# A change to a kernel

A Trainium2 kernel in raw Bass. Each change is traced through the code before it is run; then its result is given, and at the end why.

## The inputs

From the reference program:

~~~python
kernel_name = 'mk_flamingo_gated_d4_seqx_r8_1d4021'
~~~

The reference program's inputs, by name, type and shape:

~~~text
x: float32 [8, 256, 128]
ctx_1024: float32 [8, 256, 128]
mask_BxS2_if0: int32 [8, 256]
g_xattn: float32 [4]
g_ffn: float32 [4]
L0_ffn_ew: float32 [6, 3]
L0_ffn_act_w: float32 [6]
L0_ffn_We: float32 [20, 128, 128]
L0_ffn_be: float32 [20, 128]
L0_ffn_Wq: float32 [6, 128, 128]
L0_ffn_Wk: float32 [6, 128, 128]
L0_ffn_Wv: float32 [6, 128, 128]
L0_ffn_Wo: float32 [6, 128, 128]
L0_ffn_ln_g: float32 [128]
L0_ffn_ln_b: float32 [128]
L1_xattn_ln_gamma: float32 [128]
L1_xattn_ln_beta: float32 [128]
L1_xattn_w_q: float32 [128, 1024]
L1_xattn_w_kv: float32 [128, 2048]
L1_xattn_w_out: float32 [1024, 128]
L1_xattn_b_out: float32 [128]
L1_xattn_gate: float32 [1]
L1_ffn_clip_x: float32 [1]
L1_ffn_clip_down: float32 [1]
L1_ffn_w_gate: float32 [352, 128]
L1_ffn_w_up: float32 [352, 128]
L1_ffn_w_down: float32 [128, 352]
L2_xattn_W: float32 [128, 128]
L2_xattn_b: float32 [128]
L2_ffn_w1: float32 [512, 128]
L2_ffn_b1: float32 [512]
L2_ffn_w2: float32 [128, 512]
L2_ffn_b2: float32 [128]
L3_xattn_Wq: float32 [128, 128]
L3_xattn_bq: float32 [128]
L3_xattn_Wk: float32 [128, 128]
L3_xattn_bk: float32 [128]
L3_xattn_Wv: float32 [128, 128]
L3_xattn_bv: float32 [128]
L3_xattn_Wo: float32 [128, 128]
L3_xattn_bo: float32 [128]
L3_ffn_r1_w: float32 [64, 134]
L3_ffn_r1_b: float32 [64]
L3_ffn_r2_w: float32 [32, 64]
L3_ffn_w_up: float32 [32, 512, 128]
L3_ffn_w_down: float32 [32, 128, 256]
L3_ffn_a_up: float32 [16, 256, 128]
L3_ffn_a_down: float32 [16, 128, 128]
~~~

## The kernel

This version passes the check below. Parts that the changes do not touch are left out, as marked.

~~~python
from contextlib import ExitStack
import numpy as np
import concourse.bass as bass
from concourse import mybir
from concourse.alu_op_type import AluOpType as ALU
F32 = mybir.dt.float32
BF16 = mybir.dt.bfloat16
F32R = mybir.dt.float32r
U32 = mybir.dt.uint32
I32 = mybir.dt.int32
ACT = mybir.ActivationFunctionType
AX = mybir.AxisListType.X
RMAX = bass.bass_isa.ReduceOp.max
ds = bass.ds
P = 128
B, S, D = 8, 256, 128
NT = B * S // P
MASKED = -1.0e30
ROUND = 12582912.0
SLOT, PAD, TOP = 64, 3, 63
WARM = 10
class Flow:
    def __init__(self, name, dh, causal, units, node=False, padded=False):
        self.name, self.dh, self.causal, self.units = name, dh, causal, units
        self.node, self.padded = node, padded
        self.H = D // dh
        self.blocks = self.H // 2
        self.half = self.blocks // 2
        self.step = SLOT // dh
        self.pairs, self.outs = self.H // 2, self.H // 8
        self.copies = 6 + padded
        self.ring = 4 if node else 3
        self.turns = (5, 6, 7) if node else (5,)
        self.scale = float(dh) ** -0.5
# ... lines 35 to 106 left out
def flamingo(nc, T, out):
    with ExitStack() as ctx:
# ... lines 109 to 111 left out
        def sem(name):
            if name not in sems:
                sems[name] = ctx.enter_context(nc.semaphore(name))
            return sems[name]
        banks = ctx.enter_context(nc.psum_tensor("bank", [P, 8, 512], F32))
        bank = [banks[:, i, :] for i in range(8)]
        bank16 = [b.bitcast(BF16) for b in bank]
        ident = sb("ident", [P, P])
        identb = sb("identb", [P, P], BF16)
# ... lines 121 to 123 left out
        ones = sb("ones", [P, P])
        gates = sb("gates", [P, 8])
        X = sb("X", [P, NT, D])
        Qf = sb("Qf", [P, NT, D])
# ... lines 128 to 130 left out
        O = sb("O", [P, NT, D])
# ... lines 132 to 166 left out
        full = {"A": sem("full_act"), "D": sem("full_dve")}
        evac = {"A": sem("evac_act"), "D": sem("evac_dve")}
# ... lines 169 to 176 left out
        class Seat:
            def __init__(self, eng, chain=None):
                self.eng, self.chain = eng, chain
                self.links = 0
                self.barriers = 0
                self.uses = []
                self.emptied = {"A": 0, "D": 0}
                self.n = {}
            def count(self, name, k=1):
                self.n[name] = self.n.get(name, 0) + k
                return self.n[name]
            def link(self, ins):
                self.links += 1
                ins.then_inc(self.chain, 1)
                self.eng.wait_ge(self.chain, self.links)
            def barrier(self):
                self.barriers += 1
                self.eng.drain().then_inc(stage_done, 1)
                self.eng.wait_ge(stage_done, 5 * self.barriers)
            def settle(self):
                for who in "AD":
                    if self.emptied[who]:
                        self.eng.wait_ge(evac[who], self.emptied[who])
            def follow(self):
                for who in "AD":
                    past = [c for w, c in self.uses[:-3] if w == who]
                    if past:
                        self.eng.wait_ge(evac[who], past[-1])
# ... lines 205 to 209 left out
            def fill(self, who):
                j = self.next_bank(who)
                if j >= 8:
                    w, c = self.uses[j - 8]
                    self.eng.wait_ge(evac[w], c)
                return j % 8
            def take(self, who, me):
                j = self.next_bank(who)
                if who != me:
                    return None
                self.eng.wait_ge(full[me], self.emptied[me])
                return j % 8
        def rstd_dve(v, var, n, eps, scale):
# ... lines 223 to 225 left out
            d.drain().then_inc(ln_ask, 1)
            d.wait_ge(ln_answer, v.count("ln"))
# ... lines 228 to 233 left out
        def rstd_act(a, n):
            a.eng.wait_ge(ln_ask, a.count("ln"))
            a.eng.activation(st2[:, 0:n], st2[:, 0:n], ACT.Sqrt).then_inc(ln_answer, 1)
        def bc(ap, shape):
            return ap.to_broadcast(shape)
# ... lines 239 to 299 left out
        def flow_pool(g, L, base):
            e = g.eng
            for kind, u, j in L.events():
                if kind == "C":
                    if u >= 2:
                        e.wait_ge(L.stk_full, u - 1)
                    for k, src in enumerate((Qf, Kf)):
                        for t in range(2):
                            e.tensor_copy(L.permuted(L.order[:, u % 2, k, t, :], out=True),
                                          L.permuted(src[:, 2 * u + t, :])).then_inc(L.parts_in, 1)
# ... lines 310 to 320 left out
                elif kind == "S" and L.node:
# ... lines 322 to 326 left out
                    for k in range(2):
                        node = nodes[:, NODES[c][k][1], n * S:(n + 1) * S]
                        hi, lo = parts[:, u % 2, k, 0], parts[:, u % 2, k, 1]
                        e.tensor_copy(hi, node).then_inc(L.parts_in, 1)
                        e.wait_ge(L.parts_in, 4 * u + 2 * k + 1)
                        e.tensor_tensor(lo, node, hi.bitcast(F32), ALU.subtract).then_inc(L.parts_in, 1)
        def flow_pe(p, L, base):
# ... lines 334 to 357 left out
            def mask_a(g):
                if g > Pb + 1:
                    pe.wait_ge(max_done, g - 1)
                for t in range(2):
                    o = t * S + t * P
                    for x in range(2):
                        pe.matmul(bank[L.first(g - Pb) + x][:, o:o + P], identb[:, :], cmask[:, 0, :], start=(t == 0), stop=False,
                                  skip_group_check=True)
            for kind, u, j in L.events():
# ... lines 367 to 369 left out
                if kind == "W":
                    b = turning(kind, u, j)
                    pe.wait_ge(wd_in, 2 * u + 2)
                    for k in range(3):
                        e_ = NODES[u][k][0]
                        w = wd[:, k, :] if k < 2 else Wn[:, 2, u, :]
                        pe.matmul(b[:, k * P:(k + 1) * P], WeT[:, e_, :], w, start=True, stop=True,
                                  skip_group_check=True)
                        last = pe.matmul(b[:, 3 * P + k:3 * P + k + 1], w, beT[:, e_:e_ + 1], start=True, stop=True,
                                         skip_group_check=True)
# ... lines 380 to 388 left out
                elif kind == "S":
# ... lines 390 to 393 left out
                    for k in range(2):
                        hi, lo = parts[:, u % 2, k, 0], parts[:, u % 2, k, 1]
# ... lines 396 to 489 left out
        def flow_act(a, L, base):
# ... lines 491 to 493 left out
            for kind, u, j in L.events():
                g = Pb + L.pairs * u + j
                c, n = u // B, u % B
                if kind == "B":
# ... lines 498 to 501 left out
                    act.activation(Pp[:, g % 4, :, 0:w], banks[:, 2:4, 0:w], ACT.Exp,
                                   scale=L.scale).then_inc(exp_done, 1)
# ... lines 504 to 533 left out
                elif kind == "W":
                    b = bank[place[kind, u, j]]
                    act.wait_ge(w_full, u + 1)
                    for k in range(2):
                        last = act.activation(wst[:, u % 2, k, 0, :], b[:, k * P:(k + 1) * P], ACT.Identity,
                                              scale=ew[:, 3 * u + k:3 * u + k + 1])
                    last.then_inc(w_hi, 1)
        def flow_dve(v, L, base):
# ... lines 542 to 544 left out
            for kind, u, j in L.events():
                g = Pb + L.pairs * u + j
                c, n = u // B, u % B
                if kind == "A":
# ... lines 549 to 551 left out
                    A = banks[:, L.first(j):L.first(j) + 2, :]
                    if L.causal:
                        d.tensor_reduce(m[:, :, 0], A[:, :, 0:P], AX, ALU.max)
                        d.tensor_reduce(m[:, :, 1], A[:, :, S:2 * S], AX, ALU.max).then_inc(max_done, 1)
                    else:
                        d.tensor_reduce(m, A.rearrange("p h (t k) -> p h t k", t=2),
                                        AX, ALU.max).then_inc(max_done, 1)
# ... lines 559 to 576 left out
                elif kind == "R":
# ... lines 578 to 583 left out
                    d.reciprocal(R, o[:, :, :, L.dh:L.dh + 1]).then_inc(norm_done, 1)
                    d.wait_ge(norm_done, 2 * q + 1)
                    y = O[:, 2 * n:2 * n + 2, 8 * L.dh * j:8 * L.dh * (j + 1)]
                    d.tensor_tensor(y.rearrange("p t (x d) -> p t x d", d=L.dh), o[:, :, :, 0:L.dh],
                                    bc(R, [P, 2, 8, L.dh]), ALU.mult).then_inc(norm_done, 1)
# ... lines 589 to 603 left out
        def setup_sp(s):
            e = s.eng
            e.dma_start(X[:], x_rows).then_inc(dma_in, 16)
            e.dma_start(ident[:], T["c_ident"]).then_inc(dma_in, 16)
# ... lines 608 to 617 left out
        def setup_dve(v):
            v.eng.wait_ge(dma_in, 16 * v.count("in", N_IN))
# ... lines 620 to 622 left out
        def setup_act(a):
            a.eng.wait_ge(dma_in, 16 * a.count("in", N_IN))
            a.eng.activation(gates[:], gates[:], ACT.Tanh)
            a.barrier()
        def loaded(seat, n):
            seat.eng.wait_ge(dma_in, 16 * seat.count("in", n))
# ... lines 629 to 645 left out
        def l0x_sp(s):
# ... lines 647 to 653 left out
            def rows_out(b):
                e.wait_ge(norm_done, 2 * L0.outs * (b + 1))
                for j in range(2):
                    e.dma_start(T["s_heads"][b, :, j * P:(j + 1) * P, :].rearrange("h r d -> r h d"),
                                O[:, 2 * b + j, :].rearrange("p (h d) -> p h d", d=8)).then_inc(dma_out, 16)
            flow_sp(s, L0, bases[0], rows_out)
            e.wait_ge(dma_out, 16 * s.count("out", 2 * B))
# ... lines 661 to 675 left out
        def l0x_dve(v):
# ... lines 677 to 682 left out
            d.tensor_reduce(st1[:], xs, AX, ALU.add).then_inc(mean_ask, 1)
# ... lines 684 to 686 left out
            d.tensor_reduce(st1[:], sq, AX, ALU.add).then_inc(mean_ask, 1)
# ... lines 688 to 715 left out
        def transposes_pe(p, src, who="ADAD"):
# ... lines 717 to 722 left out
        def cols_pe(p, weight, srcT, who="ADAD"):
# ... lines 724 to 728 left out
        def rows_pe(p, srcT, weight, who="ADAD"):
# ... lines 730 to 737 left out
        def empty(seat, me, put, who="ADAD"):
            for c, w in enumerate(who):
                b = seat.take(w, me)
                if b is not None:
                    put(c, bank[b][:, :]).then_inc(evac[me], 1)
# ... lines 743 to 745 left out
                return seat.eng.copy(o, b) if me == "A" else seat.eng.tensor_copy(o, b)
# ... lines 747 to 758 left out
                return seat.eng.copy(o, i) if me == "A" else seat.eng.tensor_copy(o, i)
# ... lines 760 to 782 left out
        for c in range(6):
            nsrc = min(c + 1, 5)
            src = c - nsrc
# ... lines 786 to 789 left out
        def l0f_sp(s):
# ... lines 791 to 802 left out
            for dst, src in loads:
                e.dma_start(dst, src).then_inc(dma_in, 16)
# ... lines 805 to 923 left out
        def l1x_sp(s):
            e = s.eng
            for dst, src in ((w_q[:], T["L1_xattn_w_q"]), (w_kv[:], T["L1_xattn_w_kv"]),
# ... lines 927 to 931 left out
                e.dma_start(dst, src).then_inc(dma_in, 16)
# ... lines 933 to 954 left out
        def l1x_pe(p):
# ... lines 956 to 960 left out
            for kind, u, j in order1():
                g = 4 * u + j
                b, r = u // 2, u % 2
                if kind == "P":
# ... lines 965 to 969 left out
                    pe.matmul(bank[5][:, S:2 * S], w_kv[:, w], ctxA[:, b * S:(b + 1) * S],
                              start=True, stop=True, skip_group_check=True).then_inc(p_full, 1)
# ... lines 972 to 981 left out
                elif kind == "A":
# ... lines 983 to 985 left out
                    for t in range(2):
                        for x in range(2):
                            y = qk_hi[64 * x:64 * x + 64, r, j]
                            last = pe.matmul(bank[x][:, t * S:(t + 1) * S], y[:, t * P:(t + 1) * P], y[:, S:2 * S],
                                             start=(t == 0), stop=True, skip_group_check=True)
                    last.then_inc(l1_sm, 1)
                elif kind == "N":
# ... lines 993 to 996 left out
                    for t in range(2):
                        last = pe.transpose(bank16[6][:, t * P:(t + 1) * P], NM[:, t], identb[:, :])
                    last.then_inc(nm_full, 1)
                elif kind == "B":
# ... lines 1001 to 1005 left out
                    for t in range(2):
                        k = slice(S + t * P, S + (t + 1) * P)
                        for f in range(4):
                            for x in range(2):
                                rs = slice(64 * x, 64 * x + 64)
                                hi, lo = qk_hi[rs, r, j], qk_lo[rs, r, j]
                                w, m = ((hi[:, k], hi[:, 0:S]), (hi[:, k], lo[:, 0:S]), (lo[:, k], hi[:, 0:S]),
                                        (Esel[rs, 2 * j + x, :], NMT[rs, :]))[f]
                                last = pe.matmul(bank[2 + x][:, t * S:(t + 1) * S], w, m, start=(t == 0 and f == 0),
                                                 stop=(f == 3), skip_group_check=True)
                    last.then_inc(l1_st, 1)
                elif kind == "W":
# ... lines 1018 to 1023 left out
                    for k in range(2):
                        for x in range(2):
                            pe.matmul(y[64 * x:64 * x + 64, 0:S], Vr[:, u % 8, k, 2 * j + x, :],
                                      Pp[:, g % 4, x, k * S:(k + 1) * S], start=(k == 0), stop=(k == 1),
                                      skip_group_check=True)
                    pe.wait_ge(key_sum, g + 1)
                    for x in range(2):
                        last = pe.matmul(y[64 * x:64 * x + 64, S:2 * S], ones[:, 0:64], Psum[:, g % 2, x, :],
                                         start=True, stop=True, skip_group_check=True)
                    last.then_inc(l1_pv, 1)
                elif kind == "E":
# ... lines 1035 to 1037 left out
                    for c in range(8):
                        last = pe.matmul(bank[6][:, 0:S], w_out[:, c, :], AnT[:, u % 2, c, :], start=(c == 0),
                                         stop=(c == 7), skip_group_check=True)
                    last.then_inc(eo_full, 1)
                elif kind == "T":
                    pe.wait_ge(eo_copy, u + 1)
                    for t in range(2):
                        last = pe.transpose(bank[6][:, S + t * P:S + (t + 1) * P], outT[:, t * P:(t + 1) * P],
                                            ident[:, :])
                    last.then_inc(et_full, 1)
            p.barrier()
        def l1x_act(a):
# ... lines 1050 to 1055 left out
            empty(a, "A", put_affine(a, "A", xnT, gb[:, 0:1], gb[:, 1:2]))
            for kind, u, j in order1():
# ... lines 1058 to 1064 left out
                elif kind == "B":
# ... lines 1066 to 1068 left out
                    act.activation(Pp[:, g % 4], banks[:, 2:4, :], ACT.Exp,
                                   scale=float(DH1) ** -0.5).then_inc(l1_exp, 1)
# ... lines 1071 to 1074 left out
        def l1x_dve(v):
            d = v.eng
            ln_dve(v, X, Qf, 1e-5)
            ln_dve(v, Qf, Qf, 1e-5)
            loaded(v, 8)
            v.barrier()
            empty(v, "D", put_affine(v, "D", xnT, gb[:, 0:1], gb[:, 1:2]))
            v.link(d.tensor_tensor(g1[:], g1[:], gates[:, 1:2], ALU.mult))
            v.link(d.tensor_scalar(brow[:], brow[:], g1[:, 0:1], None, ALU.mult))
            v.link(d.tensor_tensor(X[:], X[:], bc(brow[:].unsqueeze(1), [P, NT, D]), ALU.add))
            for kind, u, j in order1():
                g = 4 * u + j
                b, r = u // 2, u % 2
                m = Mx[:, :, 8 * r:8 * r + 8]
                if kind == "P":
                    d.wait_ge(hi_done, g + 1)
                    d.tensor_tensor(qk_lo[:, r, j, :], bank[5], qk_hi[:, r, j, :].bitcast(F32),
                                    ALU.subtract).then_inc(lo_done, 1)
                elif kind == "A":
                    d.wait_ge(l1_sm, g + 1)
                    d.tensor_reduce(m[:, :, 2 * j:2 * j + 2].rearrange("p t h -> p h t"),
                                    banks[:, 0:2, :].rearrange("p h (t k) -> p h t k", t=2),
                                    AX, ALU.max).then_inc(l1_max, 1)
                    if j == 3:
                        d.wait_ge(l1_max, g + 1)
                        if u > 0:
                            d.wait_ge(nm_full, u)
                        top = bc(m.unsqueeze(2), [P, 2, 2, 8])
                        d.tensor_scalar(NMr[:, :, :, 0:8], top, -1.0, None, ALU.mult).then_inc(nm_in, 1)
                        d.wait_ge(nm_in, 3 * u + 1)
                        for x in range(2):
                            d.scalar_tensor_tensor(out=NMr[:, :, x, 8:16], in0=m, scalar=-1.0, in1=NMr[:, :, x, 0:8],
                                                   op0=ALU.mult, op1=ALU.subtract).then_inc(nm_in, 1)
                elif kind == "N":
                    d.wait_ge(nm_full, u + 1)
                    d.tensor_copy(NMT[:], bank16[6][:, 0:S]).then_inc(nm_free, 1)
                elif kind == "G":
                    d.wait_ge(l1_pv, g + 1)
                    if g > 0:
                        d.wait_ge(pair_done, 2 * g)
                    y = bank[4 + 3 * (j % 2)]
                    d.reciprocal(st1[:], y[:, S:2 * S]).then_inc(pair_done, 1)
                    d.wait_ge(pair_done, 2 * g + 1)
                    d.tensor_tensor(AnT[:, b % 2, 4 * r + j, :], y[:, 0:S], st1[:], ALU.mult).then_inc(pair_done, 1)
                elif kind == "T":
                    d.wait_ge(et_full, u + 1)
                    x = X[:, 2 * u:2 * u + 2, :]
                    d.scalar_tensor_tensor(out=x, in0=bank[6][:, S:2 * S].rearrange("p (t c) -> p t c", t=2),
# ... lines 1123 to 1134 stand in the diff
        xqT = sb("xqT", [P, B * S], BF16, scope=s3)
        hT = sb("hT", [P, 4, B * S], scope=s3)
        hq = sb("hq", [P, 4, B * S], BF16, scope=s3)
        gact = sb("gact", [P, 2, 512], scope=s3)
        w1 = sb("w1", [P, 2, 4, D], scope=s3)
        w1q = sb("w1q", [P, 2, 4, D], BF16, scope=s3)
        w1T = sb("w1T", [P, 2, 4, P], BF16, scope=s3)
        w2 = sb("w2", [P, 512], scope=s3)
        w2q = sb("w2q", [P, 512], BF16, scope=s3)
        w2T = sb("w2T", [P, 4, P], BF16, scope=s3)
        sw1 = sb("sw1", [P, 2, 4], scope=s3)
        iw1 = sb("iw1", [P, 2, 4], scope=s3)
        sw2 = sb("sw2", [P, 2], scope=s3)
        b1c = sb("b1c", [P, 4], scope=s3)
        b2c = sb("b2c", [P, 1], scope=s3)
        sx = sb("sx", [P, 4], scope=s3)
        clip = sb("clip", [P, 2], scope=s3)
        most = sb("most", [P, 16], scope=s3)
        top1 = sb("top1", [P, 2], scope=s3)
        diag = sb("diag", [P, 2, P], scope=s3)
# ... lines 1155 to 1170 stand in the diff
            else:
# ... lines 1172 to 1190 stand in the diff
            if Q.gated:
                v.link(d.tensor_scalar(sx[:, 2 * k:2 * k + 1], m, clip[:, k:k + 1], 1.0 / 127.0, ALU.mult, ALU.mult))
# ... lines 1193 to 1256 stand in the diff
            if not Q.gated:
                v.link(d.reciprocal(sw2[:, 1:2], sw2[:, 0:1]))
                v.link(d.tensor_tensor(b2c[:], b2c[:], sw2[:, 1:2], ALU.mult))
# ... lines 1260 to 1369 stand in the diff
        def x_loads(k):
            if k == 2:
                return [(Kf[:], T["ctx_1024"].rearrange("b (t p) c -> p (b t) c", p=P)),
                        (wx[:, 3], T["L2_WT"]), (bx[:, 3], row_bc("L2_xattn_b", D)),
                        (padi[:], T["mask_BxS2_if0"].unsqueeze(0).to_broadcast([16, B, S])),
                        (L2.rowk[:], T["c_rows"])]
            return ([(ctxT[:], T["ctxT"])] + [(wx[:, i], T[f"L3_W{n}T"]) for i, n in enumerate("qkvo")]
                    + [(bx[:, i], row_bc(f"L3_xattn_b{n}", D)) for i, n in enumerate("qkvo")]
                    + [(L3.rowk[:], T["c_rows"])])
        def x_sp(s, k):
            for dst, src in x_loads(k):
                s.eng.dma_start(dst, src).then_inc(dma_in, 16)
            s.count("in", len(x_loads(k)))
            s.barrier()
            flow_sp(s, attentions[k], bases[k])
            s.barrier()
            s.barrier()
        def x_pool(g, k):
            L = attentions[k]
            values_ones(g, L)
            if k == 3:
                g.eng.drain().then_inc(v_blank, 1)
            loaded(g, len(x_loads(k)))
            queries_blank(g, L)
            if k == 2:
                g.link(g.eng.tensor_copy(v_view(L)[:, :, :, 0:L.dh], Kf[:].rearrange("p t (h d) -> p t h d", d=L.dh)))
                g.link(g.eng.tensor_scalar(padr[:], padi[:], 1.0, MASKED, ALU.is_equal, ALU.mult))
            g.barrier()
            flow_pool(g, L, bases[k])
            g.barrier()
            g.barrier()
        def x_pe(p, k):
            loaded(p, len(x_loads(k)))
            if k == 3:
                p.eng.wait_ge(ln_ready, 1)
                transposes_pe(p, lambda t: Qf[:, t, :])
                rows_pe(p, ocol, wx[:, 0], who="DDDD")
                rows_pe(p, ctxT, wx[:, 1], who="DDDD")
                rows_pe(p, ctxT, wx[:, 2], who="DDDD")
# ... lines 1409 to 1411 left out
            transposes_pe(p, lambda t: O[:, t, :])
            rows_pe(p, ocol, wx[:, 3], who="DDDD")
            p.barrier()
        def x_act(a, k):
# ... lines 1416 to 1418 left out
            if k == 3:
                empty(a, "A", put_plain(a, "A", ocol))
                for _ in range(3):
                    empty(a, "A", None, who="DDDD")
# ... lines 1423 to 1425 left out
            empty(a, "A", put_plain(a, "A", ocol))
            empty(a, "A", None, who="DDDD")
            a.barrier()
        ln_ready, v_blank = sem("ln_ready"), sem("v_blank")
        def x_dve(v, k):
            d = v.eng
            L = attentions[k]
            ln_dve(v, X, Qf, 1e-5)
            loaded(v, len(x_loads(k)))
            if k == 3:
                d.drain().then_inc(ln_ready, 1)
                empty(v, "D", put_plain(v, "D", ocol))
                def biased(dst, i):
                    def put(c, b):
                        n = D // L.dh
                        if i == 2:
                            o = v_view(L)[:, 4 * c:4 * c + 4, :, 0:L.dh]
                            r = bx[:, i].rearrange("p (h d) -> p h d", d=L.dh).unsqueeze(1)
                            return d.tensor_tensor(o, b.rearrange("p (t h d) -> p t h d", t=4, d=L.dh),
                                                   bc(r, [P, 4, n, L.dh]), ALU.add)
                        return d.tensor_tensor(dst[:, 4 * c:4 * c + 4, :], b.rearrange("p (t c) -> p t c", t=4),
                                               bc(bx[:, i].unsqueeze(1), [P, 4, D]), ALU.add)
                    return put
                for i, dst in enumerate((Qf, Kf, V)):
                    if i == 2:
                        d.wait_ge(v_blank, 1)
                    empty(v, "D", biased(dst, i), who="DDDD")
            g = gates[:, k:k + 1]
            v.link(d.tensor_scalar(bx[:, 3], bx[:, 3], g, None, ALU.mult))
            v.link(d.tensor_tensor(X[:], X[:], bc(bx[:, 3].unsqueeze(1), [P, NT, D]), ALU.add))
# ... lines 1456 to 1458 left out
            empty(v, "D", put_plain(v, "D", ocol))
            def onto_x(c, b):
                x = X[:, 4 * c:4 * c + 4, :]
                return d.scalar_tensor_tensor(out=x, in0=b.rearrange("p (t c) -> p t c", t=4), scalar=g, in1=x,
                                              op0=ALU.mult, op1=ALU.add)
            empty(v, "D", onto_x, who="DDDD")
# ... lines 1465 to 1530 left out
        def moe_sp(s):
            e = s.eng
            for dst, src in moe_loads():
                e.dma_start(dst, src).then_inc(dma_in, 16)
# ... lines 1535 to 1576 left out
            for c in range(4):
                e.wait_ge(m_x, c + 1)
                e.dma_start(out.rearrange("b (t p) c -> p (b t) c", p=P)[:, 4 * c:4 * c + 4],
                            X[:, 4 * c:4 * c + 4]).then_inc(dma_out, 16)
# ... lines 1581 to 1604 left out
        def moe_pe(p):
# ... lines 1606 to 1642 left out
            def turn(e):
# ... lines 1644 to 1646 left out
                pe.transpose(bank[4][:, 0:CAP], xg[:, e % RING, 0:D], ident[0:CAP, 0:CAP]).then_inc(m_xt_full, 1)
# ... lines 1648 to 1680 left out
        def moe_act(a):
            act = a.eng
            rstd_act(a, NT)
            act.wait_ge(ln_ask, a.count("ln"))
# ... lines 1685 to 1688 left out
            for c, w in enumerate("ADAD"):
                b = a.take(w, "A")
                if b is not None:
                    act.copy(stT[0:7, c * 512:(c + 1) * 512], bank[b][0:7, :]).then_inc(evac["A"], 1)
            for c in range(4):
                b = a.take("A", "A")
                act.activation(hr[:, c * 512:(c + 1) * 512], bank[b][0:HID, :], ACT.Gelu).then_inc(evac["A"], 1)
            a.take("D", "A")
            act.wait_ge(ln_ask, a.count("ln"))
# ... lines 1698 to 1714 left out
            for e in range(E):
# ... lines 1716 to 1720 left out
                act.activation(sil[:, e % 2], bank[5 + e % 2][:, 0:3 * CAP].rearrange("p (k s) -> p k s", k=3),
                               ACT.Silu).then_inc(m_sil, 1)
# ... lines 1723 to 1725 left out
        def moe_dve(v):
# ... lines 1727 to 1735 left out
            d.drain().then_inc(ln_ask, 1)
# ... lines 1737 to 1742 left out
            d.wait_ge(ln_answer, v.count("ln"))
# ... lines 1744 to 1754 left out
            for c, w in enumerate("ADAD"):
                b = v.take(w, "D")
                if b is not None:
                    d.tensor_copy(stT[0:7, c * 512:(c + 1) * 512], bank[b][0:7, :]).then_inc(evac["D"], 1)
# ... lines 1759 to 1765 left out
            d.tensor_tensor(pr[:], lg, bc(m.unsqueeze(2), she), ALU.subtract).then_inc(evac["D"], 1)
            v.settle()
            d.drain().then_inc(ln_ask, 1)
            d.wait_ge(ln_answer, v.count("ln"))
# ... lines 1770 to 1793 left out
            d.tensor_copy(sc[:, 0], bank[b][:, :]).then_inc(evac["D"], 1)
            v.settle()
            def top(values, places, lists):
# ... lines 1797 to 1805 left out
            d.drain().then_inc(m_best, 1)
# ... lines 1807 to 1811 left out
            d.drain().then_inc(m_best, 1)
# ... lines 1813 to 1823 left out
            d.tensor_scalar(spare[:], slot[:, 0], 0.0, dump[:], ALU.is_le, ALU.mult).then_inc(evac["D"], 1)
# ... lines 1825 to 1880 left out
        def finish_sp(s):
            s.eng.wait_ge(dma_out, 16 * s.count("out", 0))
        block = ctx.enter_context(nc.Block())
        @block.sync
        def _(sp):
# ... lines 1886 to 1898 left out
        def _(pool):
# ... lines 1900 to 1911 left out
        def _(dve):
# ... lines 1913 to 1924 left out
        def _(pe):
# ... lines 1926 to 1938 left out
        def _(act):
# ... lines 1940 to 1986 left out
    arrays, T = {}, {}
    for name, a in laid.items():
        arrays[f"in_{name}"] = a
        T[name] = nc.dram_tensor(f"in_{name}", a.shape, _mybir.dt.from_np(a.dtype), kind="ExternalInput").ap()
# ... lines 1991 to 1993 left out
        T[y] = nc.dram_tensor(y, (2 * B * S + 2 * 80, D), F32, kind="Internal").ap()
# ... lines 1995 to 1999 left out
~~~

## The check

Each version is built for the chip and then run in the instruction-level simulator with its race detector on. The run must end, and the outputs must be finite and agree with the reference within bounds. A version can fail by a data race, a semaphore race, a deadlock, NaN or inf, wrong values, a read of memory that it has not written, or a refusal by the build. The simulator fills memory that was never written with NaN and refuses most reads of bytes that still belong to an earlier tile.

## Change 1, to the kernel above

~~~diff
--- before.py
+++ after.py
@@ -1123,12 +1123,12 @@
                                            scalar=g1[:, 0:1], in1=x, op0=ALU.mult, op1=ALU.add).then_inc(eo_free, 1)
             v.barrier()
         class Quant:
-            def __init__(self, gated, fb, names, gate):
-                self.gated, self.fb, self.names, self.gate = gated, fb, names, gate
-                self.F = 4 * fb
+            def __init__(self, i, gated, tiles, names, gate):
+                self.i, self.gated, self.tiles, self.names, self.gate = i, gated, tiles, names, gate
+                self.nk, self.F = len(tiles), sum(tiles)
                 self.nw = 2 if gated else 1
-        QUANTS = [Quant(True, 88, ("L1_ffn_w_gate", "L1_ffn_w_up", "L1_ffn_w_down"), 5),
-                  Quant(False, P, ("L2_ffn_w1", None, "L2_ffn_w2"), 6)]
+        QUANTS = [Quant(0, True, (P, P, 96), ("L1_ffn_w_gate", "L1_ffn_w_up", "L1_ffn_w_down"), 5),
+                  Quant(1, False, (P, P, P, P), ("L2_ffn_w1", None, "L2_ffn_w2"), 6)]
         assert QUANTS[0].F == 352 and QUANTS[1].F == 512
         s3 = ExitStack()
         xq = sb("xq", [P, NT, D], BF16, scope=s3)
@@ -1155,16 +1155,21 @@
         orow = sb("orow", [P, 2, P], scope=s3)
         s3.close()
         all_ask, all_done = sem("all_ask"), sem("all_done")
+        w_scaled, w_quant, x_quant, h_quant = sem("w_scaled"), sem("w_quant"), sem("x_quant"), sem("h_quant")
         def ffn_sp(s, Q, lay):
             e = s.eng
             for dst, src in lay:
                 e.dma_start(dst, src).then_inc(dma_in, 16)
             s.count("in", len(lay))
-            for _ in range(4):
+            for _ in range(2):
                 s.barrier()
         def ffn_loads(Q):
-            fb = Q.fb
-            lay = [(w1[0:fb, i], T[Q.names[i]].rearrange("(k p) d -> p k d", p=fb)) for i in range(Q.nw)]
+            lay = []
+            for i in range(Q.nw):
+                whole = sum(f == P for f in Q.tiles)
+                lay.append((w1[:, i, 0:whole], T[Q.names[i]][0:whole * P].rearrange("(k p) d -> p k d", p=P)))
+                if Q.gated:
+                    lay.append((w1[0:Q.tiles[2], i, 2], T[Q.names[i]][whole * P:Q.F]))
             lay.append((w2[:, 0:Q.F], T[Q.names[2]]))
             if Q.gated:
                 lay += [(clip[:, 0:1], row_bc("L1_ffn_clip_x", 1)), (clip[:, 1:2], row_bc("L1_ffn_clip_down", 1))]
@@ -1172,19 +1177,38 @@
                 lay += [(b1c[:], T["L2_b1"]), (b2c[:], T["L2_ffn_b2"].rearrange("(p a) -> p a", a=1))]
             return lay
         def ffn_pool(g, Q):
+            e = g.eng
             g.count("in", len(ffn_loads(Q)))
-            g.link(g.eng.memset(top1[:, 1:2], 0.0))
+            if Q.gated:
+                last = Q.tiles[2]
+                g.link(e.memset(w1[last:P, :, 2, :], 1.0))
+                g.link(e.memset(hT[last:P, 2, :], 0.0))
+                g.link(e.memset(w2q[:, Q.F:Q.nk * P], 0.0))
+            g.link(e.memset(top1[:, 1:2], 0.0))
             g.barrier()
-            for k in range(2):
-                g.eng.wait_ge(all_ask, g.count("all"))
-                g.eng.partition_all_reduce(top1[:, k:k + 1], top1[:, k:k + 1], P, bass.bass_isa.ReduceOp.max
-                                           ).then_inc(all_done, 1)
-                g.barrier()
+            def everywhere_pool(k):
+                e.wait_ge(all_ask, g.count("all"))
+                e.partition_all_reduce(top1[:, k:k + 1], top1[:, k:k + 1], P, bass.bass_isa.ReduceOp.max
+                                       ).then_inc(all_done, 1)
+            everywhere_pool(0)
+            e.wait_ge(w_scaled, Q.i + 1)
+            W, Wq = w1[:, 0:Q.nw, 0:Q.nk, :], w1q[:, 0:Q.nw, 0:Q.nk, :]
+            for i in range(Q.nw):
+                for k in range(Q.nk):
+                    o = w1[:, i, k, :]
+                    g.link(e.tensor_scalar(o, o, iw1[:, i, k:k + 1], ROUND, ALU.mult, ALU.add))
+            for i in range(Q.nw):
+                g.link(e.tensor_scalar(W[:, i], W[:, i], ROUND, -128.0, ALU.subtract, ALU.max))
+                last = e.tensor_scalar(Wq[:, i], W[:, i], 127.0, None, ALU.min)
+                if i < Q.nw - 1:
+                    g.link(last)
+            last.then_inc(w_quant, 1)
+            o = w2[:, 0:Q.F]
+            g.link(e.tensor_scalar(o, o, sw2[:, 1:2], ROUND, ALU.mult, ALU.add))
+            g.link(e.tensor_scalar(o, o, ROUND, -128.0, ALU.subtract, ALU.max))
+            e.tensor_scalar(w2q[:, 0:Q.F], o, 127.0, None, ALU.min).then_inc(w_quant, 1)
+            everywhere_pool(1)
             g.barrier()
-        def round_clip(v, src, dst, tmp, lo, hi):
-            d = v.eng
-            v.link(d.tensor_scalar(tmp, src, ROUND, ROUND, ALU.add, ALU.subtract))
-            v.link(d.tensor_scalar(dst, tmp, lo, hi, ALU.max, ALU.min))
         def act_scale(v, Q, k):
             d = v.eng
             m = top1[:, k:k + 1]
@@ -1193,64 +1217,66 @@
             else:
                 v.link(d.tensor_scalar(sx[:, 2 * k:2 * k + 1], m, 1e-8, 1.0 / 255.0, ALU.max, ALU.mult))
             v.link(d.reciprocal(sx[:, 2 * k + 1:2 * k + 2], sx[:, 2 * k:2 * k + 1]))
-        def everywhere(v, k):
-            v.eng.drain().then_inc(all_ask, 1)
-            v.eng.wait_ge(all_done, v.count("all"))
         def ffn_dve(v, Q):
             d = v.eng
-            fb, F, nw = Q.fb, Q.F, Q.nw
+            F, nw, nk = Q.F, Q.nw, Q.nk
             lo, hi = (-128.0, 127.0) if Q.gated else (0.0, 255.0)
             top = {"apply_absolute_value": Q.gated}
             ln_dve(v, X, Qf, 1e-5)
             loaded(v, len(ffn_loads(Q)))
             v.barrier()
             v.link(d.tensor_reduce(top1[:, 0:1], flat(Qf), AX, ALU.max, **top))
-            everywhere(v, 0)
+            d.drain().then_inc(all_ask, 1)
+            least = 0.0 if Q.gated else 1e-8
+            Sw, Iw = sw1[:, 0:nw, 0:nk], iw1[:, 0:nw, 0:nk]
+            for i in range(nw):
+                last = d.tensor_reduce(sw1[:, i, 0:nk], w1[:, i, 0:nk], AX, ALU.max, apply_absolute_value=True)
+            v.link(last)
+            v.link(d.tensor_reduce(sw2[:, 0:1], w2[:, 0:F], AX, ALU.max, apply_absolute_value=True))
+            d.tensor_scalar(Sw, Sw, least, 1.0 / 127.0, ALU.max, ALU.mult)
+            v.link(d.tensor_scalar(sw2[:, 0:1], sw2[:, 0:1], least, 1.0 / 127.0, ALU.max, ALU.mult))
+            d.reciprocal(Iw, Sw)
+            v.link(d.reciprocal(sw2[:, 1:2], sw2[:, 0:1]))
+            d.drain().then_inc(w_scaled, 1)
             if Q.gated:
                 v.link(d.tensor_scalar(clip[:], clip[:], 1.0, None, ALU.add))
                 v.link(d.reciprocal(clip[:], clip[:]))
+            d.wait_ge(all_done, v.count("all"))
             act_scale(v, Q, 0)
-            v.link(d.tensor_scalar(O[:], Qf[:], sx[:, 1:2], None, ALU.mult))
-            round_clip(v, O[:], xq[:], O[:], lo, hi)
-            W = w1[0:fb, 0:nw].rearrange("p a k d -> p (a k) d")
-            Sw, Iw = (t[0:fb, 0:nw].rearrange("p a k -> p (a k)") for t in (sw1, iw1))
-            v.link(d.tensor_reduce(Sw, W, AX, ALU.max, apply_absolute_value=True))
-            v.link(d.tensor_scalar(Sw, Sw, 0.0 if Q.gated else 1e-8, 1.0 / 127.0, ALU.max, ALU.mult))
-            v.link(d.reciprocal(Iw, Sw))
-            v.link(d.tensor_tensor(W, W, bc(Iw.unsqueeze(2), [fb, 4 * nw, D]), ALU.mult))
-            round_clip(v, W, w1q[0:fb, 0:nw].rearrange("p a k d -> p (a k) d"), W, -128.0, 127.0)
-            v.link(d.tensor_reduce(sw2[:, 0:1], w2[:, 0:F], AX, ALU.max, apply_absolute_value=True))
-            v.link(d.tensor_scalar(sw2[:, 0:1], sw2[:, 0:1], 0.0 if Q.gated else 1e-8, 1.0 / 127.0, ALU.max, ALU.mult))
-            v.link(d.reciprocal(sw2[:, 1:2], sw2[:, 0:1]))
-            v.link(d.tensor_scalar(w2[:, 0:F], w2[:, 0:F], sw2[:, 1:2], None, ALU.mult))
-            round_clip(v, w2[:, 0:F], w2q[:, 0:F], w2[:, 0:F], -128.0, 127.0)
-            v.link(d.tensor_scalar(Sw, Sw, sx[0:fb, 0:1], None, ALU.mult))
+            for c in range(4):
+                x, o = Qf[:, 4 * c:4 * c + 4], O[:, 4 * c:4 * c + 4]
+                v.link(d.tensor_scalar(o, x, sx[:, 1:2], ROUND, ALU.mult, ALU.add))
+                v.link(d.tensor_scalar(o, o, ROUND, lo, ALU.subtract, ALU.max))
+                d.tensor_scalar(xq[:, 4 * c:4 * c + 4], o, hi, None, ALU.min).then_inc(x_quant, 1)
+            v.link(d.tensor_scalar(Sw, Sw, sx[:, 0:1], None, ALU.mult))
             if not Q.gated:
-                v.link(d.reciprocal(iw1[:, 0], sw1[:, 0]))
-                v.link(d.tensor_tensor(b1c[:], b1c[:], iw1[:, 0], ALU.mult))
+                v.link(d.reciprocal(iw1[:, 1], sw1[:, 0]))
+                v.link(d.tensor_tensor(b1c[:], b1c[:], iw1[:, 1], ALU.mult))
                 v.link(d.tensor_scalar(b1c[:], b1c[:], ROUND, ROUND, ALU.add, ALU.subtract))
                 v.link(d.tensor_tensor(b1c[:], b1c[:], sw1[:, 0], ALU.mult))
-            v.link(d.memset(most[:], 0.0))
-            v.barrier()
+            d.drain().then_inc(x_quant, 1)
             empty(v, "D", ffn_put_t(v, "D", Q), who=FFN_T)
             for c in range(4):
-                for k in range(4):
-                    i = 4 * c + k
-                    o = hT[0:fb, k, c * 512:(c + 1) * 512]
+                for k in range(nk):
+                    i, f = nk * c + k, Q.tiles[k]
+                    o = hT[0:f, k, c * 512:(c + 1) * 512]
                     v.take("A", "D")
                     if Q.gated:
                         b = v.take("D", "D")
                         d.wait_ge(evac["A"], v.emptied["A"])
-                        d.scalar_tensor_tensor(out=o, in0=bank[b][0:fb, :], scalar=sw1[0:fb, 1, k:k + 1],
-                                               in1=gact[0:fb, i % 2, :], op0=ALU.mult,
+                        d.scalar_tensor_tensor(out=o, in0=bank[b][0:f, :], scalar=sw1[0:f, 1, k:k + 1],
+                                               in1=gact[0:f, i % 2, :], op0=ALU.mult,
                                                op1=ALU.mult).then_inc(evac["D"], 1)
-                        d.wait_ge(evac["D"], v.emptied["D"])
-                    else:
-                        d.wait_ge(evac["A"], v.emptied["A"])
-                    last = d.tensor_reduce(most[0:fb, i:i + 1], o, AX, ALU.max, **top)
+                if Q.gated:
+                    d.wait_ge(evac["D"], v.emptied["D"])
+                else:
+                    d.wait_ge(evac["A"], v.emptied["A"])
+                last = d.tensor_reduce(most[:, c:c + 1], hT[:, 0:nk, c * 512:(c + 1) * 512], mybir.AxisListType.XY,
+                                       ALU.max, **top)
             v.link(last)
-            v.link(d.tensor_reduce(top1[:, 1:2], most[:], AX, ALU.max))
-            everywhere(v, 1)
+            v.link(d.tensor_reduce(top1[:, 1:2], most[:, 0:4], AX, ALU.max))
+            d.drain().then_inc(all_ask, 1)
+            d.wait_ge(all_done, v.count("all"))
             act_scale(v, Q, 1)
             g = gates[:, Q.gate:Q.gate + 1]
             v.link(d.tensor_scalar(sw2[:, 0:1], sw2[:, 0:1], sx[:, 2:3], None, ALU.mult))
@@ -1260,110 +1286,116 @@
                 v.link(d.tensor_scalar(b2c[:], b2c[:], ROUND, ROUND, ALU.add, ALU.subtract))
                 v.link(d.tensor_tensor(b2c[:], b2c[:], sw2[:, 0:1], ALU.mult))
                 v.link(d.tensor_scalar(diag[:, 1], ident[:], b2c[:, 0:1], g, ALU.mult, ALU.mult))
-            v.link(d.tensor_scalar(diag[:, 0], ident[:], sw2[:, 0:1], g, ALU.mult, ALU.mult))
-            for k in range(4):
-                h = hT[0:fb, k]
-                v.link(d.tensor_scalar(h, h, sx[0:fb, 3:4], None, ALU.mult))
-                round_clip(v, h, hq[0:fb, k], h, lo, hi)
-            v.barrier()
+            d.tensor_scalar(diag[:, 0], ident[:], sw2[:, 0:1], g, ALU.mult, ALU.mult).then_inc(x_quant, 1)
+            def quantise(c):
+                h, o = hT[:, 0:nk, c * 512:(c + 1) * 512], hq[:, 0:nk, c * 512:(c + 1) * 512]
+                v.link(d.tensor_scalar(h, h, sx[:, 3:4], ROUND, ALU.mult, ALU.add))
+                v.link(d.tensor_scalar(h, h, ROUND, lo, ALU.subtract, ALU.max))
+                d.tensor_scalar(o, h, hi, None, ALU.min).then_inc(h_quant, 1)
             def rows_of(c, b):
                 return d.tensor_copy(orow[:].rearrange("p a c -> p (a c)"), b[:, 0:2 * P])
+            def add_rows(c):
+                b = bank[v.take("D", "D")]
+                t = O[:, 4 * c:4 * c + 4, :]
+                x = X[:, 4 * c:4 * c + 4, :]
+                row = bc(orow[:, 0].unsqueeze(1), [P, 4, D])
+                v.link(d.tensor_tensor(t, b.rearrange("p (t c) -> p t c", c=D), row, ALU.mult))
+                d.tensor_tensor(x, x, t, ALU.add).then_inc(evac["D"], 1)
+            quantise(0)
             empty(v, "D", rows_of, who="D")
             v.settle()
+            quantise(1)
+            add_rows(0)
+            quantise(2)
+            add_rows(1)
+            quantise(3)
             if not Q.gated:
+                v.settle()
                 v.link(d.tensor_tensor(X[:], X[:], bc(orow[:, 1].unsqueeze(1), [P, NT, D]), ALU.add))
+            add_rows(2)
+            add_rows(3)
             v.settle()
-            def add_rows(c, b):
-                t = O[:, 4 * c:4 * c + 4, :]
-                v.link(d.tensor_tensor(t, b.rearrange("p (t c) -> p t c", c=D),
-                                       bc(orow[:, 0].unsqueeze(1), [P, 4, D]), ALU.mult))
-                return d.tensor_tensor(X[:, 4 * c:4 * c + 4, :], X[:, 4 * c:4 * c + 4, :], t, ALU.add)
-            empty(v, "D", add_rows, who="DDDD")
             v.barrier()
         FFN_T = "ADAD"
         def ffn_put_t(seat, me, Q):
-            fb = Q.fb
             cp = seat.eng.copy if me == "A" else seat.eng.tensor_copy
             def put(c, b):
                 b = b.bitcast(BF16)
                 if c < 2:
                     return cp(xqT[:, c * 1024:(c + 1) * 1024], b)
                 if c == 2:
-                    n = 4 * Q.nw * fb
-                    return cp(w1T[:, 0:Q.nw, :, 0:fb].rearrange("p a k f -> p (a k) f"),
-                              b[:, 0:n].rearrange("p (x f) -> p x f", f=fb))
-                return cp(w2T[0:fb].rearrange("p k c -> p (k c)"), b[0:fb, 0:4 * P])
+                    n = Q.nk * Q.nw
+                    return cp(w1T[:].rearrange("p a k f -> p (a k) f")[:, 0:n],
+                              b[:, 0:n * P].rearrange("p (x f) -> p x f", f=P))
+                return cp(w2T[:, 0:Q.nk].rearrange("p k c -> p (k c)"), b[:, 0:Q.nk * P])
             return put
         def ffn_pe(p, Q):
             pe = p.eng
-            fb, nw = Q.fb, Q.nw
+            nw, nk = Q.nw, Q.nk
             p.count("in", len(ffn_loads(Q)))
             p.barrier()
-            p.barrier()
-            p.settle()
             for c, w in enumerate(FFN_T):
                 b = bank16[p.fill(w)]
                 if c < 2:
                     for k in range(8):
+                        if k % 4 == 0:
+                            pe.wait_ge(x_quant, 6 * Q.i + 2 * c + k // 4 + 1)
                         last = pe.transpose(b[:, k * P:(k + 1) * P], xq[:, 8 * c + k, :], identb[:, :])
                 elif c == 2:
-                    for x in range(4 * nw):
-                        last = pe.transpose(b[:, x * fb:(x + 1) * fb], w1q[0:fb, x // 4, x % 4, :],
-                                            identb[0:fb, 0:fb])
+                    pe.wait_ge(w_quant, 2 * Q.i + 1)
+                    for x in range(nk * nw):
+                        last = pe.transpose(b[:, x * P:(x + 1) * P], w1q[:, x // nk, x % nk, :], identb[:, :])
                 else:
-                    for k in range(4):
-                        last = pe.transpose(b[0:fb, k * P:(k + 1) * P], w2q[:, k * fb:(k + 1) * fb], identb[:, :])
+                    pe.wait_ge(w_quant, 2 * Q.i + 2)
+                    for k in range(nk):
+                        last = pe.transpose(b[:, k * P:(k + 1) * P], w2q[:, k * P:(k + 1) * P], identb[:, :])
                 last.then_inc(full[w], 1)
             p.settle()
             for c in range(4):
-                for k in range(4):
+                for k in range(nk):
                     for i, w in enumerate("AD" if Q.gated else "A"):
                         b = bank[p.fill(w)]
-                        pe.matmul(b[0:fb, :], w1T[:, i, k, 0:fb], xqT[:, c * 512:(c + 1) * 512],
+                        wk = w1T[:].rearrange("p a k f -> p (a k) f")[:, i * nk + k, 0:Q.tiles[k]]
+                        pe.matmul(b[0:Q.tiles[k], :], wk, xqT[:, c * 512:(c + 1) * 512],
                                   start=True, stop=True).then_inc(full[w], 1)
-            p.barrier()
-            p.settle()
+            pe.wait_ge(x_quant, 6 * Q.i + 6)
             b = bank[p.fill("D")]
-            for i in range(1 if Q.gated else 2):
-                last = pe.matmul(b[:, i * P:(i + 1) * P], ones[:, :], diag[:, i], start=True, stop=True,
-                                 skip_group_check=True)
-            if Q.gated:
-                last = pe.matmul(b[:, P:2 * P], ones[:, :], diag[:, 0], start=True, stop=True,
+            for i in range(2):
+                last = pe.matmul(b[:, i * P:(i + 1) * P], ones[:, :], diag[:, 0 if Q.gated else i], start=True, stop=True,
                                  skip_group_check=True)
             last.then_inc(full["D"], 1)
             for c in range(4):
+                pe.wait_ge(h_quant, 4 * Q.i + c + 1)
                 b = bank[p.fill("D")]
                 for t in range(4):
-                    for k in range(4):
-                        last = pe.matmul(b[:, t * P:(t + 1) * P], hq[0:fb, k, (4 * c + t) * P:(4 * c + t + 1) * P],
-                                         w2T[0:fb, k, :], start=(k == 0), stop=(k == 3), skip_group_check=True)
+                    for k in range(nk):
+                        f = Q.tiles[k]
+                        last = pe.matmul(b[:, t * P:(t + 1) * P], hq[0:f, k, (4 * c + t) * P:(4 * c + t + 1) * P],
+                                         w2T[0:f, k, :], start=(k == 0), stop=(k == nk - 1), skip_group_check=True)
                 last.then_inc(full["D"], 1)
             p.barrier()
         def ffn_act(a, Q):
             act = a.eng
-            fb = Q.fb
             rstd_act(a, NT)
             loaded(a, len(ffn_loads(Q)))
             if Q.gated:
                 a.link(act.activation(clip[:], clip[:], ACT.Exp, scale=-1.0))
             a.barrier()
-            a.barrier()
             empty(a, "A", ffn_put_t(a, "A", Q), who=FFN_T)
-            a.settle()
+            act.wait_ge(x_quant, 6 * Q.i + 5)
             for c in range(4):
-                for k in range(4):
-                    i = 4 * c + k
+                for k in range(Q.nk):
+                    i, f = Q.nk * c + k, Q.tiles[k]
                     b = a.take("A", "A")
                     if Q.gated:
                         if i >= 2:
                             act.wait_ge(evac["D"], a.emptied["D"] - 1)
-                        act.activation(gact[0:fb, i % 2, :], bank[b][0:fb, :], ACT.Silu,
-                                       scale=sw1[0:fb, 0, k:k + 1]).then_inc(evac["A"], 1)
+                        act.activation(gact[0:f, i % 2, :], bank[b][0:f, :], ACT.Silu,
+                                       scale=sw1[0:f, 0, k:k + 1]).then_inc(evac["A"], 1)
                         a.take("D", "A")
                     else:
                         act.activation(hT[:, k, c * 512:(c + 1) * 512], bank[b][:, :], ACT.Relu,
                                        scale=sw1[:, 0, k:k + 1], bias=b1c[:, k:k + 1]).then_inc(evac["A"], 1)
-            a.barrier()
             for _ in range(5):
                 a.take("D", "A")
             a.barrier()
~~~

### Trace

1. The diff in order.
 - `Quant`: gains `i`, `tiles` and `nk`. The gated tiles are (128,128,96), the plain ones four of 128.
 - Semaphores: `w_scaled`, `w_quant`, `x_quant` and `h_quant` are new. `ffn_sp` has 2 barriers, not 4.
 - `ffn_loads`: `w1` arrives in whole tiles plus a 96-row tail.
 - `ffn_pool`: three new memsets in the gated case, both all-reduces, and quantisation of `w1` and `w2`.
 - `ffn_dve`: weight scales first, `xq` in four chunks, an XY reduce into `most`, and `quantise` interleaved with `add_rows`.
 - `ffn_put_t`, `ffn_pe`, `ffn_act`: new strides (`nk`, P), semaphore waits in place of barriers and of some `settle` calls.

2. Do the barriers still balance? SP runs 2. Pool has one after the memsets and one last. DVE has one after `loaded` and one last. PE has the first and the last. ACT has one after the `Exp` link and one last. All five run 2, so `5 * self.barriers` is met.

3. Are all load counts and bytes right? Gated: per i, rows 0:256 go to `w1[:, i, 0:2]` and rows 256:352 to `w1[0:96, i, 2]`. That is 4 loads, plus `w2` and two clips, 7. Plain: 1+1+2=4. Every seat counts `len(ffn_loads(Q))`. Pool and PE do not wait on `dma_in`, but DVE and ACT do before the first barrier, which Pool and PE pass afterwards.

4. Is the padded tail written before it is read? DVE reduces `w1[:, i, 0:3]` on all 128 partitions. `memset(w1[96:P, :, 2, :], 1.0)` covers both i and is disjoint from the DMA's 0:96. `hT[96:P, 2, :]` is zeroed for the XY reduce and for `quantise`. `w2q[:, 352:384]` is zeroed for the third transpose. Each is linked before the barrier. Slot k=3 of gated `w1` is never read. Padding rows get maximum 1, hence a finite reciprocal, and the matmul takes only columns `0:Q.tiles[k]`.

5. DVE scales: can an unlinked result be read stale? The i=0 reduce precedes the linked i=1 reduce, and VectorE is a strict FIFO by the Trainium skill's PSUM page. `tensor_scalar(Sw…)` is followed by the linked `sw2` scale before `reciprocal(Iw, Sw)`. The `sw2` reciprocal is linked, then `drain` raises `w_scaled` to 1, and to 2 in the second FFN. Pool waits for `Q.i + 1`. No stale read remains.

6. Pool's in-place work: each per-k scale is linked, and so is the subtract/max. In the gated case, for i=0 the min is linked and for i=1 it carries `w_quant`. The `w2` chain links its first two steps, and its min carries the second increment. PE waits 1, 2 and then 3, 4. Does the DVE overwrite scalars while Pool reads them? `Sw` is updated, but Pool reads `iw1[:, 0]` in the plain case, and the bias path writes `iw1[:, 1]`. `sw2` changes only after the second `all_done`, issued after the linked readers of `sw2[:, 1:2]`. Closed.

7. All-reduce: `all_ask` is raised by drains to 1 and 2, then 3 and 4; Pool and DVE each count twice. `top1[:, 1:2]` is memset before the barrier. Could Pool sit in `everywhere_pool(1)` while someone needs it? It has already issued both weight quantisations, so PE can finish its transposes.

8. `x_quant` gets 4 chunk increments, the drain, and the diagonal: 6. PE at c=0 waits 1 at k=0 and 2 at k=4; at c=1 it waits 3 and 4. The tile read at c=1, k=7 is 15, in chunk 3. The second FFN starts at 7. ACT waits `6 * Q.i + 5`, after `sw1` and `b1c` are linked and drained. That replaces the barrier and `a.settle()` for those reads. PE waits 6 before `diag`; `diag[:, 1]` is linked earlier.

9. Transposed layout: gated c=2 holds 6*128=768 bf16 in a bank of 1024. The copy fills flat slots 0..5 of `w1T`, and PE reads `i * nk + k`, the last 1*3+2=5. Plain uses 0..3. `w2T[:, 0:nk]` is whole. The retained `p.settle()` after the transposes covers all these copies. `fill` still waits for the use eight back.

10. Main loop, gated: i = 3c+k runs 0..11. At i=2 ACT waits for D evacuations through index 0 before reusing `gact` slot 0; at i=11 it waits through index 9. DVE waits A before reading `gact`. After k=2 it waits `evac["D"]` and reduces [P,3,512] over XY into `most[:, c:c+1]`. In the plain case it waits on all four ACT tiles of c. The removed `most` memset is not missed: only columns 0:4 are read, all written. XY is an axis of the same enumeration; the Trainium skill does not say otherwise.

11. Output: `quantise(c)` links both in-place steps, and the min raises `h_quant`; PE waits 1..4, then 5..8. Does interleaving deadlock? DVE issues `quantise(0)`, takes the row bank (PE needs only `x_quant` 6), then `quantise(1)`, and `add_rows(0)` needs PE chunk 0, already allowed. Chunks 2 and 3 follow the same order. Takes are 1+4=5, matching ACT's five dummy takes.

12. Does the whole-X bias add race the unlinked X adds? In the plain case `v.settle()` waits for `evac["D"]` of `add_rows(1)` before it, and a link follows it. `O` chunks were last used by the input quantisation, long before linked instructions. In `add_rows` the PSUM read is linked before the increment that frees the bank.

13. Rounding: multiply then add `ROUND`, store, subtract and clamp gives the same integers within fp32 as the former sequence. Feature order in `w1` tiles and `w2` slices agrees: 0, 128, 256.

14. Pool operands are all SBUF, none PSUM. Pointer scalars are [P,1] fp32. Hidden callers of the removed `round_clip` or `everywhere`, and `ln_dve` scratch overlapping the early memsets, are in omitted lines and are not guessed.

15. Forecast: no fault is found. The riskiest new access is Pool's in-place `w1` rescaling against the DVE scale reads and updates; `e.wait_ge(w_scaled, Q.i + 1)` after the DVE drain closes it, with the tail covered by the memset before `g.barrier()`.

Verdict before the run: it passes the check (chance of passing: 82 in 100).

### Result

The version passed the check. It also gave the right result on a Trainium2 chip.

## Why change 1 passed

A near version produced NaN or inf:

~~~text
NonfiniteError: bank has 10 nan elements, 0.020345052083333336%
~~~

From that version to this one:

~~~diff
--- before.py
+++ after.py
@@ -1184,4 +1184,5 @@
                 g.link(e.memset(w1[last:P, :, 2, :], 1.0))
                 g.link(e.memset(hT[last:P, 2, :], 0.0))
+                g.link(e.memset(w2q[:, Q.F:Q.nk * P], 0.0))
             g.link(e.memset(top1[:, 1:2], 0.0))
             g.barrier()
@@ -1348,6 +1349,5 @@
                     pe.wait_ge(w_quant, 2 * Q.i + 2)
                     for k in range(nk):
-                        f = Q.tiles[k]
-                        last = pe.transpose(b[0:f, k * P:(k + 1) * P], w2q[:, k * P:k * P + f], identb[:, :])
+                        last = pe.transpose(b[:, k * P:(k + 1) * P], w2q[:, k * P:(k + 1) * P], identb[:, :])
                 last.then_inc(full[w], 1)
             p.settle()
~~~

The narrowest place is the third transpose of `w2` in the gated FFN. `Q.F` is 352 and `Q.nk * P` is 384, while `ffn_put_t` copies `b[:, 0:Q.nk * P]`, all 128 partitions. Every one of those bank elements must therefore be written first.

`pe.transpose(b[:, k * P:(k + 1) * P], w2q[:, k * P:(k + 1) * P], identb[:, :])` writes them all. Its input columns 352 to 383 hold zeros from `e.memset(w2q[:, Q.F:Q.nk * P], 0.0)`, which is linked before the barrier.

The near version transposed only `w2q[:, k * P:k * P + f]` into `b[0:f, ...]`. With f = 96, partitions 96 to 127 of columns 256 to 383 kept old bank contents, and the copy read them. The message fits: 10 / 0.00020345 is 49152 elements, exactly 128 × 384. Likely the ten are bf16 NaN patterns in stale fp32 words among 32 × 128 = 4096 elements; it names no instruction. The deciding rule is the message's nonfinite check on what is read, joined to the copy's shape in the code.

The output matmul reads only `w2T[0:f, k, :]`, so those rows are never used. Harm on a chip is unlikely, but not run.

The trace in hindsight. Step 4 came nearest to deciding the case: it names the zeroed `w2q[:, 352:384]` for the third transpose. Step 9 says only "`w2T[:, 0:nk]` is whole" and does not check that the transpose writes all 128 bank partitions before the copy, which is what the near version breaks. Step 15 picks another access as riskiest.

Step 5 supports `Sw` by queue order and by the intervening linked `sw2` instruction. Step 10 accepts the XY axis on the skill's silence, and step 14 leaves omitted callers and `ln_dve` scratch open. The passing build and simulator run settle the axis and the callers, and show no checker fault from the scratch. The chip result was right as well.

To carry over. When uneven tiles are padded to 128 and a full-height copy evacuates a PSUM bank, check that the transposes write every partition and column the copy reads, and that their padded input columns were written first.
